# A change to a kernel

A Trainium2 kernel in raw Bass. Each change is traced through the code before it is run; then its result is given, and at the end why.

## The kernel

This version passes the check below. Parts that the changes do not touch are left out, as marked.

~~~python
from contextlib import ExitStack
import concourse.bass as bass
from concourse import mybir
FP32 = mybir.dt.float32
BF16 = mybir.dt.bfloat16
I32 = mybir.dt.int32
U32 = mybir.dt.uint32
ALU = mybir.AluOpType
ACT = mybir.ActivationFunctionType
AX = mybir.AxisListType
NB, NT, C = 4, 256, 128
H, D = 16, 8
P = 128
TT = NT // P
# ... lines 15 to 17 left out
VW = 32
NTERM = 6
SR = NTERM * D
# ... lines 21 to 25 left out
NTILE = NB * TT + E - 1
LN_EPS = 1e-5
MASKED = -1e30
ROW = C + 1
REGION = NB * NT
NMORE = NTILE - E
PARKED = NMORE + 1
OUTS = 4
BLANK_PIECES, BLANK_ROWS = 4, 9
WARMING = {"nm1": 15, "x2T": 2, "lg": 6, "rk": 4}
AT_ONCE = 2
AT_START = (5, 1, 14)
# ... lines 38 to 69 stand in the diff
    B.tr3.3 B.sc4.3 W.v3.0 W.v4.0 B.x2T.2 B.sh3.3 B.tr4.3 B.sc5.3 B.sh4.3 B.lg.2 B.tr5.3 W.v5.0 B.sc6.3 B.sh5.3
    B.tr6.3 B.sc7.3 B.pv0.3 B.sh6.3 B.tr7.3 B.rk.2 B.sh7.3 B.nm0.3 B.pv1.3 B.nm1.3 B.ln2.3 B.x2T.3 B.lg.3 B.rk.3
""")
A_FILLS = {"A1.qkv": ("qkv0", "qkv1"), "A1.qkT": ("qkT",), "A2.pv1": ("pv0",), "A2.nm0": ("norm0",), "A2.k2T": ("k2T",),
           "A2.pv3": ("pv1",), "A2.nm1": ("norm1",), "A2.oT": ("oT",), "A2.proj": ("proj",), "A2.x1T": ("x1T",),
           "A2.q2T": ("q2T",), "A1.shT0": ("shiftT0",), "A1.shT1": ("shiftT1",)}
B_FILLS = {"B.v": ("v",), **{f"B.tr{q}": (f"tr{q}",) for q in range(NQB)}, "B.pv0": ("pv0",), "B.pv1": ("pv1",),
           "B.nm0": ("norm0",), "B.nm1": ("norm1",), "B.x2T": ("x2T",), "B.lg": ("logits",), "B.rk": ("ranks",)}
def fills(table):
    return [(b, f) for stage, step, b in ORDER for f in table.get(f"{stage}.{step}", ())]
IN_A = {use: n + 1 for n, use in enumerate(fills(A_FILLS))}
IN_B = {use: n + 1 for n, use in enumerate(fills(B_FILLS))}
SCORES = [(name, b, int(step[len(name):])) for stage, step, b in ORDER for name in (step.rstrip("0123456789"),)
          if (stage, name) in (("A1", "d"), ("A2", "st"))]
# ... lines 84 to 86 left out
def pace_points():
    points, last = {}, None
    for stage, step, b in ORDER:
        name, index = step.rstrip("0123456789"), step[len(step.rstrip("0123456789")):]
        if stage == "W":
            points[step] = last
        elif (stage, step) in PACED_BY or (stage, name) in PACED_BY:
# ... lines 94 to 106 left out
def a_full(b, use):
    return IN_A[b, use]
def b_full(b, use):
    return IN_B[b, use]
def build(nc, x_rows, x_cols, ctx_cols, wqkv_t, temperature, wproj_t, proj_b, wq_t, bq, wk_t, bk, wv_t, bv,
          er_t, router_w, router_b, w1, b1_cols, w2, b2, out):
    ctx = ExitStack()
    with ctx:
# ... lines 115 to 132 left out
        before = sb("before", [P, P], BF16)
# ... lines 134 to 138 left out
        wqkv = sb("wqkv", [P, 3 * C])
# ... lines 140 to 155 left out
        xT = sb("xT", [P, NT])
        x_tok = sb("x_tok", [P, TT, C])
        xpb = sb("xpb", [P, TT, C])
        qkv = sb("qkv", [P, TT, 3 * C])
        sq = sb("sq", [P, 4, C], BF16)
        n2 = sb("n2", [P, 4])
        n2c = sb("n2c", [P, 4])
        rn = sb("rn", [P, 4])
        qkT = sb("qkT", [P, 2, NT])
        restA = sb("restA", [P, 2, NT])
        qkn = restA[:, :, :].rearrange("p w t -> p (w t)").rearrange("p (t w d h) -> p t w d h", t=TT, w=2, d=D)
        SpA = sb("SpA", [P, 3, 2, NT], BF16)
        V1 = sb("V1", [P, TT, H, VW])
        QS0 = sb("QS0", [P, H, NT], BF16)
        KS0 = sb("KS0", [P, H // 2, NT], BF16)
# ... lines 171 to 182 left out
        st1 = sb("st1", [P, TT, 6])
# ... lines 184 to 187 left out
        x1T = sb("x1T", [P, NT])
# ... lines 189 to 192 left out
        V2 = sb("V2", [P, TT, H, VW])
# ... lines 194 to 214 left out
        st2 = sb("st2", [P, TT, 6])
# ... lines 216 to 219 left out
        x2T = sb("x2T", [P, NT])
# ... lines 221 to 256 left out
        blank = w1_sb[:, 3:5, :].rearrange("p e t -> p (e t)")[:, 0:BLANK_ROWS * ROW].rearrange("p (r c) -> p r c", c=ROW)
        flatP1 = P1[:, :, :, :, :].rearrange("p g k h q -> p (g k h q)")
        flatP2b = P2b[:, :, :, :].rearrange("p k h q -> p (k h q)")
        PICKS = 3 * H * SR
        picks = flatP2b[:, 0:PICKS].bitcast(BF16)
        pick_q, pick_k = (picks[:, i * PICKS:(i + 1) * PICKS].rearrange("p (w j m) -> p w j m", w=3, m=2 * SR) for i in range(2))
# ... lines 263 to 266 left out
        K_BLOCKS = ((0, 2, 5, 1), (1, 0, 6, 5), (2, 1, 2, 1))
        def picked_blocks(table, part, g, first, past, step):
            blocks = table[:, part, :, g * SR:(g + 1) * SR].rearrange("p j (k d) -> p j k d", d=D)[:, :, first:past:step, :]
            of_heads = identb[:, :].rearrange("p (d g j) -> p g j d", g=2, d=D)[:, g, :, :]
            return blocks, of_heads.unsqueeze(2).broadcast_to(blocks.shape)
        odd_rows = sb("odd_rows", [P, 1])
# ... lines 273 to 281 left out
        xg, = rooms(KZr, ((NTILE, ROW),))
        act_, xgT, y, res3, early_rows, slot_no, at_slot, xb2 = rooms(flatP1, ((2, F), (2, P), (OUTS, C), (2, C), (AT_ONCE, ROW), (AT_ONCE, P), (AT_ONCE * TT, P), (2, C)))
# ... lines 284 to 289 left out
        st3 = sb("st3", [P, 2, 6])
        mv3 = sb("mv3", [P, 2, 2])
        ve3 = sb("ve3", [P, 2])
        rs3 = sb("rs3", [P, 2])
        token = sb("token", [P, NTILE], I32)
        SA = pb("SA", [P, 2, 512])
        MA = pb("MA", [P, 512])
        SB = pb("SB", [P, 4, 512])
# ... lines 298 to 309 stand in the diff
            "oh_ok", "slot_ok", "row_known", "te_ok", "scat", "bias_in", "more_cols_ok", "more_in0", "more_in1", "more_in2", "more_in3", "more_in4", "more_in5", "more_in6", "xb2_ok",
            "early_in", "slot_no_ok", "at_slot_ok", "xg_in0", "xg_in1", "xg_in2", "xg_in3", "xgT_full", "xgT_ok", "gate_full", "up_full", "sg_ok", "act_ok", "down_full", "res3_ok", "st3_ok", "mv3_ok",
            "ve3_ok", "rs3_ok", "x3_ok", "o_out0", "o_out1", "o_out2", "o_out3",
        )}
        block = ctx.enter_context(nc.Block())
        def scattered(b):
            return 16 * BLANK_PIECES + 16 * TT * b
        def wait(eng, name, value):
            if not (value <= 0):
                eng.wait_ge(s[name], value)
        def turns(steps):
            for stage, step, b in ORDER:
                name, index = step.rstrip("0123456789"), step[len(step.rstrip("0123456789")):]
# ... lines 323 to 331 left out
            return next(g_ for g_ in XG_GROUPS if g_[1] <= j < g_[2])
        def wait_rows(eng, j):
            name, first, past = group_of(j)
            wait(eng, name, 16 * (past - first))
        @block.sync
        def _(sp):
# ... lines 338 to 344 stand in the diff
            load(rb_row[:, :], router_b.partition_broadcast(P), "c_in")
            load(bq_col[:, :], bq.unsqueeze(1), "c_in")
            load(bk_col[:, :], bk.unsqueeze(1), "c_in")
            load(wproj[:, :], wproj_t, "w_in")
            load(wq[:, :], wq_t, "w_in")
            load(wk[:, :], wk_t, "w_in")
            load(wv[:, :], wv_t, "w_in")
            load(wr[:, :], router_w, "w_in")
            load(er[:, :], er_t, "er_in")
            load(bias_cols[:, :, :], b1_cols, "bias_in")
            Q_ROWS = (((0, 3, 0),), ((5, 1, 1),), ((3, 2, 1),))
            K_ROWS = (((2, 3, 0),), ((5, 1, 1),), ((0, 2, 1),))
            def write_parts(dst, Sp, which, rows, name):
                for at, n, first in rows:
                    src = Sp[:, 0, which, :].unsqueeze(1).broadcast_to([P, n, NT]) if n == 3 else Sp[:, first:first + n, which, :]
                    load(dst[which, at:at + n].rearrange("w p t -> p w t"), src, name)
            def stack(parts, which):
                return parts[which].rearrange("w (d h) t -> (w d) h t", h=H)
            def half_stack(parts, which, g):
                return parts[which].rearrange("w (d g j) t -> g (w d) j t", g=2, j=H // 2)[g]
            def next_x(b):
                if b + 1 < NB:
                    sp.wait_ge(s["ma_full"], a_full(b, "qkv1"))
# ... lines 368 to 372 left out
            def q_k_out(b):
                if b == 0:
                    return
                wait(sp, "qs_in", (b - 1) * 64)
                for part in range(3):
                    sp.wait_ge(s["spa_ok"], 3 * b + part + 1)
# ... lines 379 to 382 left out
            def q_k_in(b):
# ... lines 384 to 386 left out
                sp.wait_ge(s["pa_out"], b * 96)
# ... lines 388 to 392 left out
            def shift_rows(b, a):
                sp.wait_ge(s["ma_free"], a_full(b, f"shiftT{a}"))
# ... lines 395 to 400 left out
            def residual_in(b):
                wait(sp, "xpb_ok", b)
# ... lines 403 to 407 left out
            def cross_keys(b):
                wait(sp, "kz_in", b * 32)
                for part in range(3):
                    sp.wait_ge(s["spk_ok"], 3 * b + part + 1)
# ... lines 412 to 420 left out
            def cross_queries(b):
                wait(sp, "qz_in", b * 32)
                wait(sp, "qh_in", b * 32)
                for part in range(3):
                    sp.wait_ge(s["spq_ok"], 3 * b + part + 1)
# ... lines 426 to 443 left out
            sp.wait_ge(s["sc_full"], NQB * (NB - 1))
            load(b2_row[:, :, :].rearrange("p e c -> p (e c)"), b2.rearrange("e c -> (e c)").partition_broadcast(P), "bias_in")
            sp.wait_ge(s["ma_full"], a_full(NB - 1, "pv1"))
            sp.wait_ge(s["scat"], scattered(NB - 1))
            for e in range(AT_ONCE):
                load(early_rows[:, e, :], sorted_x[e * REGION:e * REGION + SLOTS, :], "early_in")
            sp.wait_ge(s["scat"], scattered(NB))
            for e in range(E):
                load(xg[:, e, :], sorted_x[e * REGION:e * REGION + SLOTS, :], group_of(e)[0])
            sp.wait_ge(s["st_full"], 16 * NB)
            sp.wait_ge(s["sc_full"], NQB * NB)
# ... lines 455 to 459 left out
            def more_weights(d):
                e = sp.value_load(tile_e[0:1, d:d + 1], min_val=0, max_val=E - 1)
                load(more_w1[d], one(w1[bass.ds(e, 1)]), f"more_in{d}")
                load(more_w2[d], one(w2[bass.ds(e, 1)]), f"more_in{d}")
                load(more_b2[:, d, :], one(b2[bass.ds(e, 1), :]).partition_broadcast(P), f"more_in{d}")
# ... lines 465 to 473 left out
        def _(pool):
            n = [0]
            def link(ins):
                ins.then_inc(s["pchain"], 1)
                n[0] += 1
                pool.wait_ge(s["pchain"], n[0])
            g = nc.gpsimd
            link(g.memset(half[:, :], -0.5))
            link(g.memset(ident[:, :], 0.0))
            g.affine_select(out=ident[:, :], in_=ident[:, :], compare_op=ALU.not_equal, fill=1.0,
# ... lines 484 to 502 stand in the diff
                    wait(pool, *pace_point(step))
            def blank_store(b, k):
                paced(f"bl{k}")
                pool.dma_start(store[k], blank.rearrange("p r c -> p (r c)").unsqueeze(1).broadcast_to(store[k].shape)).then_inc(s["scat"], 16)
            def picks_of_both(b, k):
                paced(f"pk{k}")
                link(g.memset(wide_picks.bitcast(U32), 0))
                of_heads = identb[:, :].rearrange("p (d h) -> p h d", h=H)
                for part, first, past, step in ((0, 0, 3, 1), (1, 3, 6, 2), (2, 4, 5, 1)):
                    for at in (0, 64):
                        blocks = pick_both[:, part, :, at:at + SR].rearrange("p h (k d) -> p h k d", d=D)[:, :, first:past:step, :]
                        link(g.tensor_copy(blocks, of_heads.unsqueeze(2).broadcast_to(blocks.shape)))
                pool.sem_inc(s["both_ok"], 1)
# ... lines 516 to 522 left out
            def down_weights(b, e):
                paced(f"v{e}")
                if e < 6:
                    pool.wait_ge(s["st_full"], 16 * NB)
                pool.dma_start(w2_sb[:, e, :, :], w2[e]).then_inc(s["bigw"], 16)
            def late_constants(b):
# ... lines 529 to 531 left out
                link(g.affine_select(out=before[:, :], in_=before[:, :], compare_op=ALU.is_gt, fill=0.0,
                                     base=0, pattern=[[1, P]], channel_multiplier=-1))
                link(g.iota(x2[:, :, C], pattern=[[P, TT]], base=-NT, channel_multiplier=1, allow_small_or_imprecise_dtypes=True))
                link(g.iota(expert_row[:, :], pattern=[[REGION, E]], base=0, channel_multiplier=0, allow_small_or_imprecise_dtypes=True))
                link(g.iota(iota_e[:, :], pattern=[[1, E]], base=-E, channel_multiplier=0, allow_small_or_imprecise_dtypes=True))
                link(g.iota(iota_t[:, :], pattern=[[1, NMORE]], base=0, channel_multiplier=0, allow_small_or_imprecise_dtypes=True))
                g.iota(iota_c[:, :], pattern=[[SLOTS, NTK - 1]], base=SLOTS, channel_multiplier=0, allow_small_or_imprecise_dtypes=True).then_inc(s["consts"], 1)
            def words(tile):
                return tile[:, :, :].rearrange("p h t -> p (h t)").bitcast(U32)
            def second_stacks():
                link(g.memset(words(QS1), 0))
                link(g.memset(words(KS1), 0))
                g.memset(words(KS1[96:97, :, :]), 0x3F803F80).then_inc(s["stack_fill"], 1)
                pool.wait_ge(s["stack_fill"], 1)
            def cross_key_rows():
                link(g.memset(words(KZ), 0))
                link(g.memset(words(QH0), 0))
                g.memset(words(KS2), 0).then_inc(s["kz_fill"], 1)
                pool.wait_ge(s["kz_fill"], 1)
            def constants(b, k):
                if k == 5:
# ... lines 553 to 559 stand in the diff
                        for blk, w in enumerate((1, 2, 0, 0, 0, 1)):
                            pool.dma_start(ErS[half_ + D * blk:half_ + D * blk + D, at:at + NT], er_parts[:, w, :]).then_inc(s["er_stacked"], 16)
                        pool.dma_start(ErS[half_ + SR:half_ + SR + 1, NT + at:NT + at + 140], er_mask[:, NT:NT + 140]).then_inc(s["er_stacked"], 16)
# ... lines 563 to 568 stand in the diff
                if b > 0:
                    wait(pool, "ma_free", a_full(b - 1, "proj"))
                g.tensor_tensor(out=xpb[:, :, :], in0=x_tok[:, :, :],
                                in1=pbias[:, :].unsqueeze(1).broadcast_to([P, TT, C]), op=ALU.add).then_inc(s["xpb_ok"], 1)
            def root2(b, _):
                if b == NB - 1:
                    pool.wait_ge(s["ma_full"], a_full(b, "pv1"))
                    g.iota(slot_no[:, :, :], pattern=[[REGION, AT_ONCE], [1, P]], base=0, channel_multiplier=0, allow_small_or_imprecise_dtypes=True)\
                        .then_inc(s["slot_no_ok"], 1)
                    pool.wait_ge(s["slot_no_ok"], 1)
                root(rs2[:, :], ve2[:, :], "ve2_ok", "rs2_ok", b + 1)
            def scatter_rows(b):
                if b == NB - 1:
                    pool.wait_ge(s["early_in"], 16 * AT_ONCE)
                pool.wait_ge(s["slot_ok"], b + 1)
                for i in range(TT):
                    pool.indirect_dma_start(out=sorted_x, out_offset=bass.IndirectOffsetOnAxis(ap=slot[:, i:i + 1], axis=0),
# ... lines 586 to 592 stand in the diff
                ("B", "rk"): scatter_rows, ("W", "bl"): blank_store, ("W", "u"): up_weights, ("W", "pk"): picks_of_both, ("W", "v"): down_weights,
            })
            def root3(j, par):
                pool.wait_ge(s["ve3_ok"], j + 1)
                g.tensor_tensor(out=rs3[:, par:par + 1], in0=ve3[:, par:par + 1], in1=half[:, 0:1], op=ALU.pow).then_inc(s["rs3_ok"], 1)
            def rows_home(j, par):
                pool.wait_ge(s["x3_ok"], j + 1)
                pool.indirect_dma_start(out=out.rearrange("b t c -> (b t) c"),
                                        out_offset=bass.IndirectOffsetOnAxis(ap=token[:, j:j + 1], axis=0),
                                        in_=y[:, j % OUTS, :], in_offset=None, bounds_check=NB * NT - 1, oob_is_err=False)\
# ... lines 603 to 612 left out
        def _(act):
# ... lines 614 to 616 left out
            def a_out(b, use, dst, src):
                wait(act, "ma_full", a_full(b, use))
                copy(dst, src).then_inc(s["ma_free"], 1)
            def b_out(b, use, dst, src):
                wait(act, "mb_full", b_full(b, use))
                copy(dst, src).then_inc(s["mb_free"], 1)
# ... lines 623 to 628 stand in the diff
                    for k in range(2):
                        ins = a.activation(sq[:, 2 * i + k, :], qkv[:, i, k * C:(k + 1) * C], ACT.Square,
                                           accum_out=n2[:, 2 * i + k:2 * i + k + 1])
                ins.then_inc(s["n2_ok"], 1)
            def qkT_out(b):
                wait(act, "spa_ok", 3 * b)
                a_out(b, "qkT", qkT[:, :, :], MA[:, :].rearrange("p (w t) -> p w t", w=2))
            def stacked(b, hp):
                if hp == 0:
                    act.wait_ge(s["stack0_fill"], 1)
                    act.wait_ge(s["odd_ok"], 1)
                act.wait_ge(s["ex_full"], hp + 1)
                room = SB[:, hp % 4, :]
                copy(QS0[0:SR, column_a(0, hp), :], room[0:SR, 0:NT])
                a.activation(QS0[0:2 * SR, column_a(1, hp), :], room[0:2 * SR, 0:NT], ACT.Copy, scale=odd_rows[0:2 * SR, :])
                copy(KS0[0:2 * SR, hp, :], room[0:2 * SR, NT:2 * NT]).then_inc(s["ex_out"], 1)
# ... lines 645 to 650 stand in the diff
                wait(act, f"m_out{a}", b * 16)
                a_out(b, f"shiftT{a}", nmT[:, a, :], MAb[0:TT * H // 2, 0:P])
            def exp1(b, u):
                hp, kt = divmod(u, 2)
                grp, i = divmod(hp, 2)
                act.wait_ge(s["st_full"], b * 16 + u + 1)
                if u == 8:
                    act.wait_ge(s["ma_full"], a_full(b, "pv0"))
                a.activation(P1[:, grp % 2, kt, 2 * i:2 * i + 2, :].rearrange("p h t -> p (h t)"),
                             SA[:, bank_a("st", b, u), :], ACT.Exp).then_inc(s["exp1"], 1)
            def weighed1(b, grp):
                if grp % 2:
                    a_out(b, f"pv{grp // 2}", OT1[:, :], MA[:, :])
            def first_heads(b, n):
# ... lines 665 to 668 left out
                copy(to[0:SR, :, 0:64:2], room[0:SR, :, 0:64:2])
                copy(to[64:64 + SR, :, 1:64:2], room[64:64 + SR, :, 1:64:2]).then_inc(s["first_ok"], 1)
            def rough(qb):
                return Sm if qb in (2, 3) else Sb
            def copy_scores(b, qb):
# ... lines 674 to 682 left out
                copy(rough(qb)[:, qb % 2, :], SB[:, banks_b(qb)[0], :]).then_inc(s["copied"], 1)
            def exp2(b, qb):
                act.wait_ge(s["shifted"], b * NQB + qb + 1)
                qs, at = slice(QB * (qb % 4), QB * (qb % 4) + QB), banks_b(qb)[0]
                if qb < 4:
                    a.activation(P2a[:, :, qs], SB[:, at, :].rearrange("p (h q) -> p h q", h=H), ACT.Exp)\
                        .then_inc(s["exp2"], 1)
                else:
                    a.activation(P2b[:, :, :, qs].rearrange("p k h q -> p (k h) q"),
                                 SB[:, at:at + 2, :].rearrange("p k (h q) -> p (k h) q", h=H), ACT.Exp).then_inc(s["exp2"], 1)
            def cross_query_rows(b, k):
# ... lines 694 to 699 stand in the diff
                for g in range(2):
                    blocks, of_heads = picked_blocks(pick_q, part, g, begin, past, step)
                    ins = copy(blocks, of_heads)
            ins.then_inc(s["pick_q_ok"], 1)
            turns({
                ("A1", "qkv"): qkv_out, ("A1", "qkT"): qkT_out, ("A1", "ex"): stacked, ("A1", "vcp"): values, ("A1", "shT"): shifts, ("A1", "k"): cross_query_rows,
                ("A2", "st"): exp1, ("A2", "pv"): weighed1,
                ("A2", "oT"): lambda b: a_out(b, "oT", O1T[:, :], MA[:, 0:NT]),
                ("A2", "x1T"): lambda b: a_out(b, "x1T", x1T[:, :], MA[:, 0:NT]),
                ("B", "gt"): first_heads, ("B", "sc"): copy_scores, ("B", "sh"): exp2,
                ("B", "pv"): lambda b, qt: b_out(b, f"pv{qt}", OT2[:, :], MB[:, :]),
                ("B", "x2T"): lambda b: b_out(b, "x2T", x2T[:, :], MB[:, 0:NT]),
# ... lines 712 to 715 left out
            def rows_out(j, par):
                wait(act, "up_full", j - 1)
                act.wait_ge(s["xgT_full"], j + 1)
                copy(xgT[:, par, :], (MA, MB)[par][:, 0:P]).then_inc(s["xgT_ok"], 1)
# ... lines 720 to 737 left out
        def _(dve):
            v = nc.vector
            n = [0]
            def link(ins):
                ins.then_inc(s["dchain"], 1)
                n[0] += 1
                dve.wait_ge(s["dchain"], n[0])
            def part_ok(ins, name, number):
                ins.then_inc(s[name], 1)
                wait(dve, name, number)
            def words(tile):
                return tile[:, :, :].rearrange("p h t -> p (h t)").bitcast(U32)
            TWO_ONES = 0x3F803F80
            v.memset(early[:, :], 0.0).then_inc(s["fill"], 1)
            v.memset(two_ones[:, :].bitcast(U32), TWO_ONES).then_inc(s["pattern_ok"], 1)
# ... lines 753 to 763 stand in the diff
            def value_ones(values_, name):
                link(v.memset(values_[:, :, :, :], 0.0))
                v.memset(values_[:, :, :, D:D + 1], 1.0).then_inc(s[name], 1)
            def split_er():
                link(v.memset(ErS[:, :].bitcast(U32), 0))
                link(v.memset(er_mask[:, :], MASKED))
# ... lines 770 to 775 left out
            def later_query_rows():
                v.memset(words(QZ), TWO_ONES).then_inc(s["qz_fill"], 1)
            def small_constants():
                link(v.memset(parity[:, :], 0.0))
                link(v.memset(parity[0:64, 0:NT:2], 1.0))
                link(v.memset(parity[64:128, 1:NT:2], 1.0))
                v.memset(ones_b[:, :], 1.0).then_inc(s["fill"], 1)
                dve.wait_ge(s["consts"], 2)
                link(v.memset(cnt[:, :], 0.0))
                for one_ in sums:
                    ins = v.memset(one_[:, :], 0.0)
# ... lines 787 to 794 stand in the diff
                part_ok(v.tensor_copy(p[1], rest), ready, 3 * b + 2)
                v.tensor_tensor(out=p[2], in0=rest, in1=p[1], op=ALU.subtract).then_inc(s[ready], 1)
            def layer_norm(b, r, st, mv, ve, rs, dst, ntiles, ve_ok, rs_ok, done):
                for t in range(ntiles):
                    link(v.bn_stats(st[:, t, :], r[:, t, :]))
                v.memset(pad[:, :], 0.0)
                for t in range(ntiles):
                    ins = v.bn_aggr(mv[:, t, :], st[:, t, :])
                link(ins)
                v.tensor_scalar(ve[:, :], mv[:, :, 1], LN_EPS, None, ALU.add).then_inc(s[ve_ok], 1)
                wait(dve, rs_ok, b + 1)
                for t in range(ntiles):
                    ins = v.tensor_scalar(dst[:, t, 0:C], r[:, t, :], mv[:, t, 0:1], rs[:, t:t + 1], ALU.subtract, ALU.mult)
                ins.then_inc(s[done], 1)
            def normalise(box, rden, dst):
# ... lines 810 to 821 stand in the diff
                                           in1=trow[:, :, :].rearrange("p d h -> p h d"), op0=ALU.mult, op1=ALU.mult)
                    ins = v.tensor_scalar(qkn[:, i, 1, :, :].rearrange("p d h -> p h d"),
                                          qkv[:, i, C:2 * C].rearrange("p (h d) -> p h d", d=D),
                                          rn[:, 2 * i + 1:2 * i + 2], None, ALU.mult)
                ins.then_inc(s["qkn_ok"], 1)
            def split_q_k(b):
                dve.wait_ge(s["ma_free"], a_full(b, "qkT"))
                if b == 1:
                    dve.wait_ge(s["ex_full"], H // 2)
                if b > 1:
                    wait(dve, "pa_out", (b - 1) * 96)
                split([SpA[:, k, :, :] for k in range(3)], qkT[:, :, :], restA[:, :, :], "spa_ok", b)
# ... lines 834 to 838 left out
            def norm1(b, pair):
                dve.wait_ge(s["ma_full"], a_full(b, f"norm{pair}"))
                normalise(MA[:, :].rearrange("p (q h w) -> p q h w", q=TT, w=VW), rden1[:, :, :],
                          O1[:, :, 64 * pair:64 * pair + 64].rearrange("p q (h d) -> p q h d", d=D)).then_inc(s["ma_free"], 1)
            def residual1(b):
                dve.wait_ge(s["ma_full"], a_full(b, "proj"))
                dve.wait_ge(s["xpb_ok"], b + 1)
                v.tensor_tensor(out=res1[:, :, :], in0=MA[:, 0:NT].rearrange("p (t c) -> p t c", t=TT), in1=xpb[:, :, :],
                                op=ALU.add).then_inc(s["ma_free"], 1)
            def ln1(b, _):
                dve.wait_ge(s["ma_free"], a_full(b, "proj"))
                layer_norm(b, res1, st1, mv1, ve1, rs1, x1s[b % 2], TT, "ve1_ok", "rs1_ok", "x1_ok")
            def keys2(b):
                if b == 0:
                    dve.wait_ge(s["c_in"], 16 * 5)
                dve.wait_ge(s["ma_full"], a_full(b, "k2T"))
                v.tensor_scalar(qk2T[:, 1, :], MA[:, 0:NT], bk_col[:, :], None, ALU.add).then_inc(s["ma_free"], 1)
                dve.wait_ge(s["ma_free"], a_full(b, "k2T"))
                wait(dve, "pk_out", b * 48)
                split([SpB[:, k, 1, :] for k in range(3)], qk2T[:, 1, :], restB[:, 1, :], "spk_ok", b)
            def queries2(b):
                if b == 0:
                    dve.wait_ge(s["c_in"], 16 * 5)
                dve.wait_ge(s["ma_full"], a_full(b, "q2T"))
                v.tensor_scalar(qk2T[:, 0, :], MA[:, 0:NT], bq_col[:, :], float(D) ** -0.5, ALU.add, ALU.mult)\
                    .then_inc(s["ma_free"], 1)
                dve.wait_ge(s["ma_free"], a_full(b, "q2T"))
# ... lines 866 to 872 left out
            def one_half(b, q):
                z = Zs[b % 2][:, :, q]
                v.tensor_tensor(out=z, in0=z, in1=parity[:, q].unsqueeze(1).broadcast_to([P, H, q.stop - q.start]), op=ALU.mult).then_inc(s["z_ok"], 1)
            def last_heads(b, n):
# ... lines 877 to 881 left out
                v.tensor_copy(to[64:64 + SR, :, 1:64:2], room[64:64 + SR, :, 1:64:2]).then_inc(s["last_ok"], 1)
# ... lines 883 to 903 left out
            def ln2(b, _):
# ... lines 905 to 937 left out
            dve.sem_inc(s["mb_free"], 1)
# ... lines 939 to 941 left out
                ("B", "v"): values2, ("B", "gt"): last_heads, ("B", "build"): first_queries, ("B", "rest"): other_queries, ("B", "sc"): max_tiles, ("B", "tr"): maxima2, ("B", "nm"): norm2,
# ... lines 943 to 953 left out
            v.scalar_tensor_tensor(out=tile_row[:, :], in0=iota_t[:, :], scalar=float(SLOTS), in1=skipped[:, :],
                                   op0=ALU.mult, op1=ALU.add).then_inc(s["row_known"], 1)
# ... lines 956 to 967 left out
            def glu(j, par):
                wait(dve, "down_full", j - 1)
                dve.wait_ge(s["up_full"], j + 1)
                for k in range(F // P):
                    q = slice(k * P, (k + 1) * P)
                    dve.wait_ge(s["sg_ok"], j * (F // P) + k + 1)
                    ins = v.scalar_tensor_tensor(out=act_[:, par, q], in0=UP[par][0][:, q], scalar=column(j, k),
                                                 in1=sg[:, par, q], op0=ALU.add, op1=ALU.mult)
                ins.then_inc(s["act_ok"], 1)
# ... lines 977 to 982 left out
            def residual3(j, par):
# ... lines 984 to 986 left out
                v.tensor_tensor(out=res3[:, par, :], in0=SB[:, 2 + par, 0:C], in1=xb2[:, par, :], op=ALU.add).then_inc(s["res3_ok"], 1)
                dve.wait_ge(s["res3_ok"], j + 1)
                v.bn_stats(st3[:, par, :], res3[:, par, :]).then_inc(s["st3_ok"], 1)
                dve.wait_ge(s["st3_ok"], j + 1)
                v.memset(pad[:, :], 0.0)
                v.bn_aggr(mv3[:, par, :], st3[:, par, :]).then_inc(s["mv3_ok"], 1)
                dve.wait_ge(s["mv3_ok"], j + 1)
                v.tensor_scalar(ve3[:, par:par + 1], mv3[:, par, 1:2], LN_EPS, None, ALU.add).then_inc(s["ve3_ok"], 1)
            def norm3(j, par):
                wait(dve, f"o_out{j % OUTS}", 16 * (j // OUTS))
                dve.wait_ge(s["rs3_ok"], j + 1)
                name, first, past = group_of(j)
# ... lines 999 to 1018 left out
        def _(pe):
            mm = nc.tensor.matmul
            def tr(dst, src, idn):
                return nc.tensor.transpose(dst, src, idn)
            def a_box(b, use):
                wait(pe, "ma_free", a_full(b, use) - 1)
            def b_box(b, use):
                wait(pe, "mb_free", b_full(b, use))
            def stay_busy(n):
                for _ in range(n):
                    mm(SB[:, 3, :], identb[:, :], identb[:, :].unsqueeze(1).broadcast_to([P, 4, P]), start=True, stop=True)
            def project_x(b):
                if b == 0:
                    stay_busy(AT_START[0])
# ... lines 1033 to 1040 stand in the diff
                pe.wait_ge(s["qkn_ok"], b + 1)
                a_box(b, "qkT")
                for w in range(2):
                    for i in range(TT):
                        last = tr(MA[:, w * NT + i * P:w * NT + (i + 1) * P], qkn[:, i, w, :, :].rearrange("p d h -> p (d h)"), ident[:, :])
                last.then_inc(s["ma_full"], 1)
            def stack_heads(b, hp):
                wait(pe, "ex_out", hp - 3)
                if hp == 0:
                    pe.wait_ge(s["pick_q_ok"], 1)
                    pe.wait_ge(s["pick_k_ok"], 1)
                room = SB[:, hp % 4, :]
                for part in range(3):
                    if hp == 0:
                        pe.wait_ge(s["spa_ok"], part + 1)
                    for which, table in ((0, pick_q), (1, pick_k)):
                        last = mm(room[0:2 * SR, which * NT:(which + 1) * NT], table[:, part, hp, :], SpA[:, part, which, :],
                                  start=(part == 0 and which == 0), stop=(part == 2 and which == 1), skip_group_check=True)
# ... lines 1059 to 1065 left out
            def scores1(b, u):
# ... lines 1067 to 1069 left out
                if b > 0 and u == 0:
                    pe.wait_ge(s["qs_in"], b * 64)
# ... lines 1072 to 1076 left out
            def transpose_shifts(b, a):
                pe.wait_ge(s["negm1_ok"], b * 16 + 8 * a + 8)
                a_box(b, f"shiftT{a}")
                tr(MAb[0:TT * H // 2, 0:P], negm1[:, a, :, :, :].rearrange("p q g j -> p (q g j)"), identb[:, :]).then_inc(s["ma_full"], 1)
            def scores_t(b, u):
# ... lines 1082 to 1085 left out
                mm(SA[:, bank, :], KSs[b % 2][:, hp, kt * P:(kt + 1) * P], QSs[b % 2][:, column_a(0, hp):column_a(1, hp) + 1:4, :], start=True, stop=True).then_inc(s["st_full"], 1)
            def weigh1(b, grp):
                if grp == 0:
                    pe.wait_ge(s["v1_ok"], b + 1)
# ... lines 1090 to 1097 left out
                if grp % 2:
                    last.then_inc(s["ma_full"], 1)
            def transpose_o(b, pair):
# ... lines 1101 to 1105 left out
                last.then_inc(s["ma_full"], 1)
# ... lines 1107 to 1110 left out
            def o_to_cols(b):
                a_box(b, "oT")
                transpose_rows(O1).then_inc(s["ma_full"], 1)
            def project_o(b):
# ... lines 1115 to 1117 left out
                last.then_inc(s["ma_full"], 1)
            def x1_to_cols(b):
                pe.wait_ge(s["x1_ok"], b + 1)
                a_box(b, "x1T")
                transpose_rows(x1s[b % 2]).then_inc(s["ma_full"], 1)
            def project_q2(b):
                a_box(b, "q2T")
                mm(MA[:, 0:NT], wq[:, :], x1T[:, :], start=True, stop=True).then_inc(s["ma_full"], 1)
            def project_k2(b):
                pe.wait_ge(s["cT_in"], b * 16 + 16)
                a_box(b, "k2T")
                mm(MA[:, 0:NT], wk[:, :], cT[:, :], start=True, stop=True).then_inc(s["ma_full"], 1)
# ... lines 1130 to 1134 left out
            def stack_queries(b, n):
                if n == 0:
                    pe.wait_ge(s["both_ok"], 1)
                    pe.wait_ge(s["exp1"], 16 * NB)
# ... lines 1139 to 1141 left out
                for part in range(3):
                    if n == 0:
                        pe.wait_ge(s["spq_ok"], 3 * b + part + 1)
# ... lines 1145 to 1150 left out
            def scores2(b, qb):
                if qb == 0:
                    cross_constants(b)
                    pe.wait_ge(s["kz_in"], b * 32 + (64 if b == NB - 1 else 32))
# ... lines 1155 to 1161 left out
                if b == NB - 1 and qb == 4:
                    pe.wait_ge(s["z_ok"], 2 * NB - 1)
# ... lines 1164 to 1234 left out
            def cross_constants(b):
                if b == 0:
                    pe.wait_ge(s["fill"], 3)
                    pe.wait_ge(s["er_stacked"], 16 * 14)
            def first_weights(b):
                if b == 0:
                    pe.wait_ge(s["w_in"], 16 * 5)
                    pe.wait_ge(s["fill"], 1)
                    pe.wait_ge(s["stack0_fill"], 1)
            def keep_busy(b, step):
                if b == NB - 1:
                    pe.wait_ge(s["ma_free"], len(IN_A))
# ... lines 1247 to 1361 left out
~~~

## The check

Each version is built for the chip and then run in the instruction-level simulator with its race detector on. The run must end, and the outputs must be finite and agree with the reference within bounds. A version can fail by a data race, a semaphore race, a deadlock, NaN or inf, wrong values, a read of memory that it has not written, or a refusal by the build. The simulator fills memory that was never written with NaN and refuses most reads of bytes that still belong to an earlier tile. The race detector takes semaphore waits and drains, with what follows from them, as order. Queue order serves between TensorE's matmuls and transposes, except in the row-tile case below; on another engine it does not order a compute instruction's write after an earlier compute instruction's read, whatever the distance. It also counts as data races, when nothing orders them, two engines on one PSUM bank and 32-partition quadrant, reads included; two matmuls from different row tiles of one tiling mode into one bank and quadrant; and two Pool instructions in which different Q7 cores both read or both write the same 16 partitions, the cores being counted from each operand's start partition. A wait on an engine's compute instruction covers its earlier compute instructions. Most reads of SBUF or PSUM bytes last written under another tensor's name are refused, padding included.

## Change 1, to the kernel above

~~~diff
--- before.py
+++ after.py
@@ -38,32 +38,32 @@
 def steps_of(text):
     return tuple((stage, step, int(batch)) for stage, step, batch in (x.split(".") for x in text.split()))
 ORDER = steps_of("""
-    A1.qkv.0 A1.vcp.0 A1.k1.1 A1.qkn.0 W.bl0.0 W.bl1.0 W.bl2.0 W.bl3.0 A1.qkT.0 A1.k5.0 A1.k2.0 A1.qkv.1 A1.ex0.0
-    A1.ex1.0 A1.d0.0 A1.d1.0 A1.ex2.0 A1.ex3.0 A2.cx.0 A1.d2.0 A1.d3.0 A2.xpb.0 A1.d4.0 A1.d5.0 A1.ex4.0 A1.d6.0
-    A1.d7.0 A1.ex5.0 A1.d8.0 A1.d9.0 A1.shT0.0 A1.shin0.0 A1.ex6.0 A1.d10.0 A1.d11.0 A1.ex7.0 A1.d12.0 A1.d13.0
-    W.v6.0 A1.d14.0 A1.d15.0 A1.shT1.0 A1.qkn.1 A2.st0.0 A1.k4.0 A2.st1.0 A1.qkT.1 A2.st2.0 A2.st3.0 A2.st4.0
-    A2.st5.0 A1.k6.0 A2.st6.0 A2.st7.0 A1.qsin.1 A2.pv0.0 A2.pv1.0 A2.st8.0 A2.st9.0 A2.k2T.0 A2.st10.0 A2.st11.0
-    A2.nm0.0 A2.st12.0 A1.k3.1 A2.st13.0 A2.st14.0 W.u0.0 A2.st15.0 A2.pv2.0 A2.pv3.0 A1.d0.1 A1.d1.1 A1.d2.1
-    A1.d3.1 A2.nm1.0 A1.d4.1 A1.vcp.1 A1.d5.1 A2.oT.0 A1.d6.1 A2.proj.0 A1.d7.1 A2.ln1.0 A1.k0.1 B.v.0 A1.qkv.2
-    A1.shT0.1 A1.shin0.1 A2.x1T.0 A2.q2T.0 A1.d8.1 A1.d9.1 A1.d10.1 A1.d11.1 A1.d12.1 A1.d13.1 A1.d14.1 A1.d15.1
-    A1.qkn.2 A2.st0.1 A2.st1.1 A1.shT1.1 A1.shin1.1 B.build.0 A2.st2.1 A2.st3.1 A2.st4.1 A2.st5.1 A2.st6.1 A1.qkT.2
-    A2.st7.1 B.rest.0 A2.pv0.1 A2.pv1.1 A2.st8.1 A2.cx.1 B.sc0.0 A2.nm0.1 A2.st9.1 A2.st10.1 B.tr0.0 B.sc1.0
-    A2.st11.1 A2.st12.1 W.u1.0 W.v7.0 B.sc2.0 A1.qsin.2 B.tr1.0 A2.xpb.1 A2.st13.1 A2.st14.1 A2.k2T.1 A2.st15.1
-    B.sc3.0 B.tr2.0 B.sh0.0 A2.pv2.1 A2.pv3.1 B.sh1.0 A1.d0.2 B.tr3.0 A1.d1.2 A2.nm1.1 A1.d2.2 B.sc4.0 B.sh2.0
-    A2.oT.1 B.sh3.0 A1.d3.2 B.tr4.0 A2.proj.1 A2.ln1.1 B.sc5.0 B.pv0.0 A1.d4.2 A2.x1T.1 A1.d5.2 B.sh4.0 B.nm0.0
-    A2.q2T.1 A1.d6.2 A1.d7.2 B.tr5.0 A1.vcp.2 A1.qkv.3 B.sc6.0 B.sh5.0 A1.d8.2 A1.d9.2 B.tr6.0 A1.qkn.3 B.sc7.0
-    A1.d10.2 B.sh6.0 A1.shT0.2 A1.shin0.2 B.tr7.0 A1.d11.2 A1.d12.2 A2.xpb.2 B.sh7.0 A1.d13.2 A1.d14.2 B.build.1
-    B.pv1.0 A1.d15.2 A2.st0.2 B.nm1.0 A2.st1.2 A2.st2.2 B.ln2.0 B.v.1 A2.st3.2 W.u2.0 A1.shT1.2 A1.shin1.2 B.sc0.1
-    B.rest.1 A2.st4.2 A2.st5.2 A2.pv0.2 A2.st6.2 B.x2T.0 A2.st7.2 B.sc1.1 A2.cx.2 B.lg.0 A2.pv1.2 B.tr0.1 B.sc2.1
-    B.tr1.1 A2.st8.2 A2.st9.2 B.sh0.1 B.rk.0 A1.qkT.3 B.sh1.1 B.sc3.1 B.tr2.1 A2.nm0.2 A2.st10.2 B.sc4.1 A1.qsin.3
-    A2.st11.2 A2.st12.2 B.tr3.1 W.u3.0 A2.k2T.2 W.pk0.0 A2.st13.2 B.sh2.1 W.u4.0 A2.st14.2 B.sh3.1 A2.st15.2 B.tr4.1
-    A2.pv2.2 B.sc5.1 A2.pv3.2 B.sh4.1 B.tr5.1 A2.nm1.2 A1.d0.3 A1.d1.3 A2.oT.2 A1.d2.3 A2.proj.2 A2.ln1.2 B.sc6.1
-    B.sh5.1 B.pv0.1 A1.d3.3 A1.d4.3 A2.x1T.2 B.nm0.1 A2.q2T.2 A1.d5.3 B.tr6.1 A1.d6.3 A1.vcp.3 B.sc7.1 A1.d7.3
-    B.tr7.1 A1.d8.3 B.sh6.1 A1.d9.3 B.sh7.1 A1.d10.3 A1.shT0.3 A1.shin0.3 A1.d11.3 A1.d12.3 B.pv1.1 A1.d13.3
-    A1.d14.3 B.v.2 B.build.2 B.nm1.1 B.rest.2 A1.d15.3 B.sc0.2 B.sc1.2 B.tr0.2 A2.st0.3 B.sc2.2 A2.st1.3 B.tr1.2
-    A2.st2.3 B.sc3.2 B.tr2.2 B.sh0.2 B.sh1.2 B.ln2.1 A2.st3.3 B.tr3.2 A1.shT1.3 A1.shin1.3 A2.st4.3 B.sc4.2 A2.st5.3
-    A2.pv0.3 B.x2T.1 A2.st6.3 A2.st7.3 B.lg.1 B.sh2.2 B.sh3.2 B.tr4.2 A2.st8.3 A2.st9.3 A2.xpb.3 A2.pv1.3 B.rk.1
-    B.sc5.2 A2.st10.3 B.pv0.2 A2.cx.3 A2.nm0.3 B.sh4.2 B.tr5.2 A2.k2T.3 A2.st11.3 A2.st12.3 B.sh5.2 B.sc6.2
+    A1.qkv.0 A1.qkn.0 A1.k1.1 A1.k7.0 W.bl0.0 W.bl1.0 W.bl2.0 W.bl3.0 A1.qkT.0 A1.vcp.0 A1.k0.0 A1.k4.0 A1.k6.0
+    A1.k5.0 A1.k2.0 A1.ex0.0 A1.ex1.0 A1.d0.0 A1.d1.0 A1.ex2.0 A1.ex3.0 A1.qkv.1 A2.cx.0 A1.d2.0 A1.d3.0 A2.xpb.0
+    A1.d4.0 A1.d5.0 A1.ex4.0 A1.d6.0 A1.d7.0 A1.ex5.0 A1.d8.0 A1.d9.0 A1.shT0.0 A1.shin0.0 A1.ex6.0 A1.d10.0
+    A1.d11.0 A1.ex7.0 A1.d12.0 A1.d13.0 W.v6.0 A1.d14.0 A1.d15.0 A1.shT1.0 A1.qkn.1 A2.st0.0 A2.st1.0 A1.qkT.1
+    A2.st2.0 A2.st3.0 A2.st4.0 A2.st5.0 A2.st6.0 A2.st7.0 A1.qsin.1 A2.pv0.0 A2.pv1.0 A2.st8.0 A2.st9.0 A2.k2T.0
+    A2.st10.0 A2.st11.0 A2.nm0.0 A2.st12.0 A1.k3.1 A2.st13.0 A2.st14.0 W.u0.0 A2.st15.0 A2.pv2.0 A2.pv3.0 A1.d0.1
+    A1.d1.1 A1.d2.1 A1.d3.1 A2.nm1.0 A1.d4.1 A1.vcp.1 A1.d5.1 A2.oT.0 A1.d6.1 A2.proj.0 A1.d7.1 A2.ln1.0 A1.k8.1
+    B.v.0 A1.qkv.2 A1.shT0.1 A1.shin0.1 A2.x1T.0 A2.q2T.0 A1.d8.1 A1.d9.1 A1.d10.1 A1.d11.1 A1.d12.1 A1.d13.1
+    A1.d14.1 A1.d15.1 A1.qkn.2 A2.st0.1 A2.st1.1 A1.shT1.1 A1.shin1.1 B.build.0 A2.st2.1 A2.st3.1 A2.st4.1 A2.st5.1
+    A2.st6.1 A1.qkT.2 A2.st7.1 B.rest.0 A2.pv0.1 A2.pv1.1 A2.st8.1 A2.cx.1 B.sc0.0 A2.nm0.1 A2.st9.1 A2.st10.1
+    B.tr0.0 B.sc1.0 A2.st11.1 A2.st12.1 W.u1.0 W.v7.0 B.sc2.0 A1.qsin.2 B.tr1.0 A2.xpb.1 A2.st13.1 A2.st14.1
+    A2.k2T.1 A2.st15.1 B.sc3.0 B.tr2.0 B.sh0.0 A2.pv2.1 A2.pv3.1 B.sh1.0 A1.d0.2 B.tr3.0 A1.d1.2 A2.nm1.1 A1.d2.2
+    B.sc4.0 B.sh2.0 A2.oT.1 B.sh3.0 A1.d3.2 B.tr4.0 A2.proj.1 A2.ln1.1 B.sc5.0 B.pv0.0 A1.d4.2 A2.x1T.1 A1.d5.2
+    B.sh4.0 B.nm0.0 A2.q2T.1 A1.d6.2 A1.d7.2 B.tr5.0 A1.vcp.2 A1.qkv.3 B.sc6.0 B.sh5.0 A1.d8.2 A1.d9.2 B.tr6.0
+    A1.qkn.3 B.sc7.0 A1.d10.2 B.sh6.0 A1.shT0.2 A1.shin0.2 B.tr7.0 A1.d11.2 A1.d12.2 A2.xpb.2 B.sh7.0 A1.d13.2
+    A1.d14.2 B.build.1 B.pv1.0 A1.d15.2 A2.st0.2 B.nm1.0 A2.st1.2 A2.st2.2 B.ln2.0 B.v.1 A2.st3.2 W.u2.0 A1.shT1.2
+    A1.shin1.2 B.sc0.1 B.rest.1 A2.st4.2 A2.st5.2 A2.pv0.2 A2.st6.2 B.x2T.0 A2.st7.2 B.sc1.1 A2.cx.2 B.lg.0 A2.pv1.2
+    B.tr0.1 B.sc2.1 B.tr1.1 A2.st8.2 A2.st9.2 B.sh0.1 B.rk.0 A1.qkT.3 B.sh1.1 B.sc3.1 B.tr2.1 A2.nm0.2 A2.st10.2
+    B.sc4.1 A1.qsin.3 A2.st11.2 A2.st12.2 B.tr3.1 W.u3.0 A2.k2T.2 W.pk0.0 A2.st13.2 B.sh2.1 W.u4.0 A2.st14.2 B.sh3.1
+    A2.st15.2 B.tr4.1 A2.pv2.2 B.sc5.1 A2.pv3.2 B.sh4.1 B.tr5.1 A2.nm1.2 A1.d0.3 A1.d1.3 A2.oT.2 A1.d2.3 A2.proj.2
+    A2.ln1.2 B.sc6.1 B.sh5.1 B.pv0.1 A1.d3.3 A1.d4.3 A2.x1T.2 B.nm0.1 A2.q2T.2 A1.d5.3 B.tr6.1 A1.d6.3 A1.vcp.3
+    B.sc7.1 A1.d7.3 B.tr7.1 A1.d8.3 B.sh6.1 A1.d9.3 B.sh7.1 A1.d10.3 A1.shT0.3 A1.shin0.3 A1.d11.3 A1.d12.3 B.pv1.1
+    A1.d13.3 A1.d14.3 B.v.2 B.build.2 B.nm1.1 B.rest.2 A1.d15.3 B.sc0.2 B.sc1.2 B.tr0.2 A2.st0.3 B.sc2.2 A2.st1.3
+    B.tr1.2 A2.st2.3 B.sc3.2 B.tr2.2 B.sh0.2 B.sh1.2 B.ln2.1 A2.st3.3 B.tr3.2 A1.shT1.3 A1.shin1.3 A2.st4.3 B.sc4.2
+    A2.st5.3 A2.pv0.3 B.x2T.1 A2.st6.3 A2.st7.3 B.lg.1 B.sh2.2 B.sh3.2 B.tr4.2 A2.st8.3 A2.st9.3 A2.xpb.3 A2.pv1.3
+    B.rk.1 B.sc5.2 A2.st10.3 B.pv0.2 A2.cx.3 A2.nm0.3 B.sh4.2 B.tr5.2 A2.k2T.3 A2.st11.3 A2.st12.3 B.sh5.2 B.sc6.2
     A2.st13.3 A2.st14.3 A2.pv2.3 A2.st15.3 W.v0.0 B.tr6.2 B.sc7.2 W.v1.0 A2.pv3.3 B.nm0.2 B.sh6.2 A2.nm1.3 B.tr7.2
     A2.oT.3 B.sh7.2 A2.proj.3 B.pv1.2 A2.ln1.3 W.v2.0 A2.x1T.3 B.nm1.2 A2.q2T.3 B.v.3 B.gt0.3 B.sc0.3 B.ln2.2
     B.gt1.3 B.tr0.3 B.sc1.3 B.sc2.3 B.sh0.3 W.u5.0 W.u6.0 B.rest.3 B.tr1.3 W.u7.0 B.sc3.3 B.tr2.3 B.sh1.3 B.sh2.3
@@ -298,12 +298,13 @@
         MB = pb("MB", [P, 512])
         MAb = MA[:, :].bitcast(BF16)
         MBb = MB[:, :].bitcast(BF16)
+        FIRST = SB[:, 2, :]
         UP = ([SA[:, 0, :], SA[:, 1, :]], [SB[:, 0, :], SB[:, 1, :]])
         s = {n: sem(n) for n in (
             "wqkv_in", "w_in", "temp_in", "c_in", "er_in", "fill", "stack0_fill", "picks_clear", "pick_q_ok", "pick_k_ok", "odd_ok", "ex_full", "ex_out", "v1_fill", "ident_ok", "consts", "er_split", "er_stacked", "bigw",
             "dchain", "pchain",
             "ma_full", "ma_free", "mb_full", "mb_free",
-            "xT_in", "xtok_in", "n2_ok", "n2c_ok", "rn_ok", "qkn_ok", "v1_ok", "xpb_ok", "spa_ok", "pa_out", "qs_in",
+            "xT_in", "tile1_ok", "xtok_in", "n2_ok", "n2c_ok", "rn_ok", "qkn_ok", "v1_ok", "xpb_ok", "spa_ok", "pa_out", "qs_in",
             "stack_fill", "sa_full", "negm1_ok", "m_out0", "m_out1", "m_in0", "m_in1", "st_full", "exp1", "ve1_ok", "rs1_ok", "x1_ok",
             "cT_in", "spk_ok", "spq_ok", "pk_out", "pq_out", "pattern_ok", "z_fill", "qz_fill", "kz_fill", "qh_fill", "kz_in", "qh_in", "qz_in", "z_ok", "both_ok", "gt_full0", "gt_full1", "first_ok", "last_ok", "sc_full", "copied", "maxed", "shifted",
             "exp2", "ve2_ok", "rs2_ok", "x2_ok",
@@ -338,7 +339,6 @@
             def load(dst, src, name):
                 sp.dma_start(dst, src).then_inc(s[name], 16)
             load(xT[:, :], x_cols[0], "xT_in")
-            load(wqkv[:, :], wqkv_t, "wqkv_in")
             load(temp[:, :], temperature.partition_broadcast(P), "temp_in")
             load(pbias[:, :], proj_b.partition_broadcast(P), "c_in")
             load(bv_row[:, :], bv.partition_broadcast(P), "c_in")
@@ -484,19 +484,20 @@
                             base=0, pattern=[[-1, P]], channel_multiplier=1).then_inc(s["ident_ok"], 1)
             pool.wait_ge(s["ident_ok"], 1)
             g.tensor_copy(identb[:, :], ident[:, :]).then_inc(s["consts"], 1)
-            link(g.memset(QS0[:, :, :].rearrange("p h t -> p (h t)").bitcast(U32), 0))
-            link(g.memset(KS0[:, :, :].rearrange("p h t -> p (h t)").bitcast(U32), 0))
-            g.memset(KS0[96:97, :, :].rearrange("p h t -> p (h t)").bitcast(U32), 0x3F803F80).then_inc(s["stack0_fill"], 1)
-            pool.wait_ge(s["stack0_fill"], 1)
-            link(g.memset(odd_rows[:, :], 1.0))
-            g.affine_select(out=odd_rows[:, :], in_=odd_rows[:, :], compare_op=ALU.is_gt, fill=0.0,
-                            base=1 - SR, pattern=[[0, 1]], channel_multiplier=1).then_inc(s["odd_ok"], 1)
-            pool.wait_ge(s["odd_ok"], 1)
             link(g.memset(V1[:, :, :, :], 0.0))
             g.memset(V1[:, :, :, D:D + 1], 1.0).then_inc(s["v1_fill"], 1)
             pool.wait_ge(s["v1_fill"], 1)
-            link(g.memset(blank, 0.0))
-            link(g.iota(blank[:, :, C:ROW], pattern=[[0, BLANK_ROWS], [0, 1]], base=NB * NT, channel_multiplier=1, allow_small_or_imprecise_dtypes=True))
+            link(g.memset(QS0[:, :, :].rearrange("p h t -> p (h t)").bitcast(U32), 0))
+            link(g.memset(KS0[:, :, :].rearrange("p h t -> p (h t)").bitcast(U32), 0))
+            def first_fills():
+                g.memset(KS0[96:97, :, :].rearrange("p h t -> p (h t)").bitcast(U32), 0x3F803F80).then_inc(s["stack0_fill"], 1)
+                pool.wait_ge(s["stack0_fill"], 1)
+                link(g.memset(odd_rows[:, :], 1.0))
+                g.affine_select(out=odd_rows[:, :], in_=odd_rows[:, :], compare_op=ALU.is_gt, fill=0.0,
+                                base=1 - SR, pattern=[[0, 1]], channel_multiplier=1).then_inc(s["odd_ok"], 1)
+                pool.wait_ge(s["odd_ok"], 1)
+                link(g.memset(blank, 0.0))
+                link(g.iota(blank[:, :, C:ROW], pattern=[[0, BLANK_ROWS], [0, 1]], base=NB * NT, channel_multiplier=1, allow_small_or_imprecise_dtypes=True))
             store = sorted_x.rearrange("(p k m r) c -> k p m (r c)", p=P, k=BLANK_PIECES, r=BLANK_ROWS)
             def paced(step):
                 if pace_point(step):
@@ -553,7 +554,7 @@
                     second_stacks()
                 if k == 2:
                     cross_key_rows()
-                if k == 0:
+                if k == 8:
                     g.memset(words(QH1), 0).then_inc(s["qh_fill"], 1)
                     pool.wait_ge(s["er_split"], 1)
                     for half_, at in ((0, 0), (64, 1)):
@@ -563,6 +564,14 @@
             def root(dst, src, needs, ready, count):
                 wait(pool, needs, count)
                 g.tensor_tensor(out=dst, in0=src, in1=half[:, 0:src.shape[1]], op=ALU.pow).then_inc(s[ready], 1)
+            def root_norms(b):
+                if b > 0:
+                    root(rn[:, :], n2c[:, :], "n2c_ok", "rn_ok", TT + b)
+                    return
+                for i in range(TT):
+                    root(rn[:, 2 * i:2 * i + 2], n2c[:, 2 * i:2 * i + 2], "n2c_ok", "rn_ok", i + 1)
+                pool.wait_ge(s["rn_ok"], TT)
+                first_fills()
             def add_bias(b):
                 pool.wait_ge(s["xtok_in"], b * 16 + 16)
                 pool.wait_ge(s["c_in"], 16 * 5)
@@ -586,7 +595,7 @@
                                             in_=x2[:, i, :], in_offset=None).then_inc(s["scat"], 16)
             turns({
                 ("A1", "qkT"): late_constants, ("A1", "k"): constants,
-                ("A1", "qkn"): lambda b: root(rn[:, :], n2c[:, :], "n2c_ok", "rn_ok", b + 1),
+                ("A1", "qkn"): root_norms,
                 ("A2", "xpb"): add_bias,
                 ("A2", "ln"): lambda b, _: root(rs1[:, :], ve1[:, :], "ve1_ok", "rs1_ok", b + 1),
                 ("B", "ln"): root2,
@@ -623,6 +632,13 @@
             def qkv_out(b):
                 wait(act, "qkn_ok", b)
                 wait(act, "v1_ok", b)
+                if b == 0:
+                    act.wait_ge(s["ma_full"], a_full(b, "qkv0"))
+                    for k in range(2):
+                        ins = a.activation(sq[:, k, :], MA[:, k * C:(k + 1) * C], ACT.Square, accum_out=n2[:, k:k + 1])
+                    ins.then_inc(s["n2_ok"], 1)
+                    a_out(b, "qkv0", qkv[:, 0, :], MA[:, 0:3 * C])
+                    return
                 for i in range(TT):
                     a_out(b, f"qkv{i}", qkv[:, i, :], MA[:, 0:3 * C])
                     act.wait_ge(s["ma_free"], a_full(b, f"qkv{i}"))
@@ -645,6 +661,7 @@
             def values(b):
                 if b == 0:
                     act.wait_ge(s["v1_fill"], 1)
+                    act.wait_ge(s["ma_free"], a_full(b, "qkv1"))
                 a.activation(V1[:, :, :, 0:D], qkv[:, :, 2 * C:3 * C].rearrange("p t (h d) -> p t h d", d=D), ACT.Copy)\
                     .then_inc(s["v1_ok"], 1)
             def shifts(b, a):
@@ -694,6 +711,7 @@
                 if k == 1:
                     act.wait_ge(s["pattern_ok"], 1)
                     copy(Z[:, :, :].rearrange("p h t -> p (h t)").bitcast(FP32), two_ones[:, :].broadcast_to([P, H * NT // 2])).then_inc(s["z_fill"], 1)
+            a.dma_start(wqkv[:, :], wqkv_t).then_inc(s["wqkv_in"], 16)
             act.wait_ge(s["picks_clear"], 1)
             act.wait_ge(s["consts"], 1)
             for part, begin, past, step in Q_BLOCKS:
@@ -753,11 +771,13 @@
             v.memset(picks.bitcast(U32), 0).then_inc(s["picks_clear"], 1)
             dve.wait_ge(s["picks_clear"], 1)
             dve.wait_ge(s["consts"], 1)
-            for part, begin, past, step in K_BLOCKS:
-                for g in range(2):
-                    blocks, of_heads = picked_blocks(pick_k, part, g, begin, past, step)
-                    ins = v.tensor_copy(blocks, of_heads)
-            ins.then_inc(s["pick_k_ok"], 1)
+            def pick_keys(parts):
+                for part, begin, past, step in parts:
+                    for g in range(2):
+                        blocks, of_heads = picked_blocks(pick_k, part, g, begin, past, step)
+                        ins = v.tensor_copy(blocks, of_heads)
+                return ins
+            pick_keys(K_BLOCKS[0:2])
             dve.wait_ge(s["temp_in"], 16)
             link(v.reciprocal(temp[:, :], temp[:, :]))
             link(v.tensor_scalar(trow[:, :, :], temp[:, :].unsqueeze(1).broadcast_to([P, D, H]), 1.0 / D, None, ALU.mult))
@@ -787,8 +807,8 @@
                 link(ins)
                 link(v.tensor_copy(start[:, :], expert_row[:, :]))
             def constants(b, k):
-                if k not in (1, 2, 5):
-                    {0: split_er, 3: small_constants, 4: lambda: value_ones(V2, "fill"), 6: later_query_rows}[k]()
+                if k not in (1, 2, 5, 8):
+                    {7: lambda: pick_keys(K_BLOCKS[2:3]).then_inc(s["pick_k_ok"], 1), 0: split_er, 3: small_constants, 4: lambda: value_ones(V2, "fill"), 6: later_query_rows}[k]()
             def split(p, whole, rest, ready, b):
                 part_ok(v.tensor_copy(p[0], whole), ready, 3 * b + 1)
                 link(v.tensor_tensor(out=rest, in0=whole, in1=p[0], op=ALU.subtract))
@@ -810,12 +830,33 @@
                 link(v.reciprocal(rden, box[:, :, :, D]))
                 return v.tensor_tensor(out=dst, in0=box[:, :, :, 0:D],
                                        in1=rden.unsqueeze(3).broadcast_to([P, box.shape[1], box.shape[2], D]), op=ALU.mult)
+            def first_norms():
+                dve.wait_ge(s["ma_full"], a_full(0, "qkv1"))
+                v.tensor_copy(qkv[:, 1, :], FIRST[:, 0:3 * C]).then_inc(s["tile1_ok"], 1)
+                wait(dve, "tile1_ok", 1)
+                dve.sem_inc(s["ma_free"], 1)
+                dve.wait_ge(s["n2_ok"], 1)
+                v.tensor_scalar(n2c[:, 0:2], n2[:, 0:2], 1e-24, None, ALU.max).then_inc(s["n2c_ok"], 1)
+                for k in range(2):
+                    half_ = qkv[:, 1, k * C:(k + 1) * C]
+                    ins = v.scalar_tensor_tensor(out=sq[:, 2 + k, :], in0=half_, scalar=1.0, in1=half_, op0=ALU.mult, op1=ALU.mult,
+                                                 accum_out=n2[:, 2 + k:3 + k])
+                link(ins)
+                v.tensor_scalar(n2c[:, 2:4], n2[:, 2:4], 1e-24, None, ALU.max).then_inc(s["n2c_ok"], 1)
             def clamp_norms(b):
+                if b == 0:
+                    first_norms()
+                    return
                 dve.wait_ge(s["n2_ok"], b + 1)
                 v.tensor_scalar(n2c[:, :], n2[:, :], 1e-24, None, ALU.max).then_inc(s["n2c_ok"], 1)
             def scale_q_k(b):
-                dve.wait_ge(s["rn_ok"], b + 1)
+                if b == 0:
+                    dve.wait_ge(s["ma_free"], a_full(b, "qkv1"))
+                else:
+                    dve.wait_ge(s["rn_ok"], TT + b)
                 for i in range(TT):
+                    if b == 0:
+                        dve.wait_ge(s["rn_ok"], i + 1)
                     v.scalar_tensor_tensor(out=qkn[:, i, 0, :, :].rearrange("p d h -> p h d"),
                                            in0=qkv[:, i, 0:C].rearrange("p (h d) -> p h d", d=D),
                                            scalar=rn[:, 2 * i:2 * i + 1],
@@ -1033,8 +1074,9 @@
                     pe.wait_ge(s["wqkv_in"], 16)
                 pe.wait_ge(s["xT_in"], b * 16 + 16)
                 for i in range(TT):
-                    a_box(b, f"qkv{i}")
-                    mm(MA[:, 0:3 * C], xT[:, i * P:(i + 1) * P], wqkv[:, :], start=True, stop=True).then_inc(s["ma_full"], 1)
+                    if b > 0:
+                        a_box(b, f"qkv{i}")
+                    mm((FIRST if b == 0 and i == 1 else MA)[:, 0:3 * C], xT[:, i * P:(i + 1) * P], wqkv[:, :], start=True, stop=True).then_inc(s["ma_full"], 1)
                     if b == 0:
                         stay_busy(AT_START[i + 1])
             def transpose_q_k(b):
~~~

### Trace

1. Hunks, in order.
- `ORDER`: batch 0 reordered. It now starts qkv.0, qkn.0, k1, k7, bl0-3, qkT.0, vcp.0, k0, k4, k6, k5, k2, ex0, ex1, d0, d1, ex2, ex3, qkv.1. The old `A1.k0.1` becomes `A1.k8.1`.
- `FIRST = SB[:, 2, :]`; new semaphore `tile1_ok`.
- The `wqkv` load leaves SP.
- Pool prologue: V1 fill first, then the QS0 and KS0 zeroing; the `KS0[96:97]` row, `odd_rows` and `blank` go into `first_fills`.
- Pool `constants`: k 0 becomes k 8.
- `root_norms`: two `rn` halves for b = 0, then `first_fills`; `n2c_ok` counted as TT + b.
- `qkv_out(0)`: Square from MA into `sq[:, 0:2]` and `n2[:, 0:2]`, then a copy of tile 0 only.
- `values(0)`: new wait `ma_free` ≥ 2.
- The `wqkv` DMA is issued from ACT.
- `pick_keys` split; the third block goes to step k7 with `pick_k_ok`.
- VectorE `constants`: k 7 added, k 8 skipped.
- `first_norms`, `clamp_norms`, `scale_q_k`: tile 1 from FIRST, `sq[:, 2:4]`, `n2[:, 2:4]`, `n2c`.
- `project_x`: no `a_box` for b = 0; tile 1 goes to FIRST.

2. `ma_full` and `ma_free` counts. IN_A gives qkv0.0 = 1, qkv1.0 = 2, qkT.0 = 3, then qkv0.1 = 4, qkv1.1 = 5, shiftT0.0 = 6. Before the change, each `ma_free` increment belonged to the one fill that the preceding `a_box` let through, so value n named one producer. Now PE issues both batch-0 matmuls without `a_box`. ScalarE raises `ma_free` with the copy in `a_out(b, "qkv0", ...)` after `ma_full` ≥ 1. VectorE raises it with `dve.sem_inc(s["ma_free"], 1)` after `ma_full` ≥ 2 and `tile1_ok` ≥ 1. Nothing orders these two: VectorE's wait on `n2_ok` comes after its increment, and that signal precedes ScalarE's copy. So value 1 is ambiguous.

3. Does anything wait on `ma_free` ≥ 1? The old waits of value 1 were `a_box(0, "qkv1")`, now under `if b > 0`, and `act.wait_ge(s["ma_free"], a_full(b, "qkv0"))` in `qkv_out`, now skipped by the `return`. The remaining early waits are `values(0)` ≥ 2, `scale_q_k(0)` ≥ 2 and `a_box(0, "qkT")` ≥ 2. The third increment is the qkT copy, which needs `ma_full` ≥ 3, which needs `ma_free` ≥ 2. Value 2 can therefore be reached only by these two increments together, in either order, and every such wait covers both the copy out of MA and the copy into `qkv[:, 1, :]`. No printed wait rests on the ambiguous value.

4. PSUM banks at the start. MA is its own bank; FIRST is SB bank 2; `stay_busy` writes SB bank 3. ScalarE reads MA alone until qkT; VectorE reads bank 2 while PE writes bank 3. The Trainium skill, "PSUM — Partial Sum Buffer", puts the collision at the same bank and quadrant, so these three streams are apart. 384 fp32 columns fit a 512-column bank, and `start=True` opens it. MA has no earlier user, so dropping `a_box` at i = 0 loses only a wait of value 0.

5. Who writes bank 2 next? `stack_heads(0, 2)`, room `SB[:, 2 % 4, :]`, whose `ex_out` wait is −1 and vanishes. It follows the qkT transposes on PE, which waited `ma_free` ≥ 2, and VectorE's increment came after `wait(dve, "tile1_ok", 1)`. The read of FIRST is finished by then. ScalarE's read of bank 2 in `stacked(0, 2)` waits `ex_full` ≥ 3, downstream of the same chain.

6. Norms for b = 0. ScalarE writes `n2[:, 0:2]`, signalling `n2_ok` = 1 on the second Square, which covers the first. VectorE clamps after that wait: `n2c_ok` = 1. Its two `scalar_tensor_tensor` read `qkv[:, 1, ...]` after `tile1_ok`, write `sq[:, 2:4]` and `n2[:, 2]`, `n2[:, 3]`, disjoint from ScalarE's columns; `link(ins)` precedes the read of `n2[:, 2:4]`; `n2c_ok` = 2. Both SBUF inputs start at partition 0. The Trainium skill, "VectorE: DVE Perf Modes", states that an op writing out its accumulator exists as a main instruction plus an accumulator read; the builder's handling of `accum_out` on this op is not printed and is not counted against the change.

7. Pool: i = 0 waits `n2c_ok` ≥ 1, `rn[:, 0:2]` with `half[:, 0:2]`, `rn_ok` = 1; i = 1 waits ≥ 2, `rn_ok` = 2. `half` was read at width 4 already. The two operate on disjoint columns with all operands from partition 0. For b = 1, 2, 3: `n2c_ok` reaches 3, 4, 5, matching TT + b; `rn_ok` reaches 3, 4, 5, matching `scale_q_k`. `n2_ok` gains one per batch, so b + 1 holds. The VectorE wiring of qkn lies in left-out lines.

8. Reuse at b = 1. `qkv_out(1)` waits `qkn_ok` ≥ 1 and `v1_ok` ≥ 1. `qkn_ok` sits on VectorE's last scale instruction and covers its earlier accesses to `sq`, `n2`, `qkv`. ScalarE's own Squares are covered through `n2_ok`, which VectorE waited on. VectorE's write of `n2c` for b = 1 follows its wait `rn_ok` ≥ 2, so Pool's reads are done. vcp.0 precedes qkv.1 on ScalarE, so the `v1_ok` wait can be met.

9. `first_fills` moved later. QS0 and KS0 memsets are linked before it; `KS0[96:97]` starts after that link. `blank` is linked before bl0, since qkn.0 precedes `W.bl0.0` on Pool. Could `stack0_fill` deadlock? `stacked` waits at ex0, long after. `first_weights(0)` waits `fill` ≥ 1 (VectorE prologue), `stack0_fill` and `w_in` ≥ 80; its call site is left out. The printed `project_x` begins with `stay_busy` and the `wqkv_in` wait and shows no such call, and `fill` and the stacks are not its operands.

10. Picks. `pick_k_ok` rises at k7 on the last copy and covers the four prologue copies; blocks are written after the `picks_clear` wait as before. k7 precedes qkT.0, and PE needs it at ex0.

11. k steps. VectorE runs `split_er` (k0), V2 fill (k4), QZ fill (k6) after `split_q_k(0)`. `er_split` is raised before Pool's wait at k8, which stands where k0 stood. `fill` still gains early, V2, `ones_b`: 3 in all, on one engine, in the same order. Pool ignores k 0, 4, 6, 7; ScalarE acts only on k 1. Whether ErS, `er_mask`, V2 or QZ share bytes with other rooms depends on left-out lines; V2 has its own `sb`. Lines 770 to 775 of `split_er`, which should hold its wait on `er_in`, are left out too; that load is issued by SP before any wait.

12. `a.dma_start(wqkv...)`: a plain fp32 load; the Trainium skill, "DMA: Bandwidth & Descriptors", names ACT as a hardware descriptor queue. `wqkv_in` keeps a single DMA, waited at 16.

13. qkv.1 moved after ex3: `a_box(1, "qkv0")` waits `ma_free` ≥ 3, the qkT.0 copy, earlier on ScalarE. `next_x(0)` waits `ma_full` ≥ 2, which covers both reads of `xT`. ScalarE meets ex0-3 before `qkv_out(1)`, in PE's order.

14. Weighing. No certain fault appears in the printed lines. The riskiest new item is the pair of unordered `ma_free` increments, with the later overwrite of bank 2; both are closed by `wait(pe, "ma_free", a_full(b, use) - 1)` at qkT.0, value 2, together with `wait(dve, "tile1_ok", 1)`. Remaining doubt lies with `accum_out` on VectorE and left-out aliasing. The forecast is a pass.

Verdict before the run: it passes the check (chance of passing: 66 in 100).

### Result

The version passed the check.

## Why change 1 passed

A near version failed with a data race:

~~~text
RaceCondition: Serialization hazard (Pool instruction with Q7 core 6 writing SBUF partitions 96-111 then Pool instruction with Q7 core 0 writing SBUF partitions 96-111): the earlier instruction is Pool instruction #15 and engine Pool is only synchronized with Pool instructions through #13 when the current instruction issues; two Q7 cores both reading, or both writing, the same 16 SBUF partitions at the same time can corrupt data and hang the Pool engine (seen on trn2 hardware). Make the Pool engine wait for the earlier instruction's completion before it issues the current one.
Earlier instruction:
[cut]
~~~

From that version to this one:

~~~diff
--- before.py
+++ after.py
@@ -571,4 +571,5 @@
                 for i in range(TT):
                     root(rn[:, 2 * i:2 * i + 2], n2c[:, 2 * i:2 * i + 2], "n2c_ok", "rn_ok", i + 1)
+                pool.wait_ge(s["rn_ok"], TT)
                 first_fills()
             def add_bias(b):
~~~

The tightest place is on Pool. `first_fills` opens with `g.memset(KS0[96:97, :, :]...)`. Before the change, that line followed the linked KS0 zeroing with nothing in between. Now two `root` calls stand between them; they write `rn` from partition 0 and are not linked.

The rule comes from the message and the check: two Pool instructions in which different Q7 cores write the same 16 partitions need a wait, whatever the tensors. Cores count from each operand's start partition. The memset writes partition 96 alone and starts there, so core 0 is counted as writing 96-111; a write starting at 0 gives those partitions to core 6. `pool.wait_ge(s["rn_ok"], TT)` waits for value 2, which needs both roots, before the memset issues.

The near version lacks only that line. The message is cut, but #13 is likely the KS0 zeroing, #15 likely the second `root`, and the current instruction likely the memset.

The Trainium skill, "GPSIMD Engine Reference", agrees that consecutive Pool instructions are no barrier between cores. The message reports the hazard as seen on trn2; this kernel on a chip is not run.

The trace in hindsight. The trace reached the pass without the deciding line. Step 9 cleared the `KS0[96:97]` memset by the earlier link ("starts after that link"). That link does not cover the two `root` writes issued after it, and `pool.wait_ge(s["rn_ok"], TT)` is never quoted. Step 14 ranked the `ma_free` pair as riskiest instead; steps 2, 3 and 5 close that risk with correct counts.

Steps 7 (qkn wiring), 9 (`first_weights` call site) and 11 (aliasing, `er_in` wait) rested on left-out lines. The result settles these and VectorE's `accum_out` for the build and the simulator only.

To carry over. When a Pool instruction that starts at a partition such as 96 is moved, check the Pool instructions now issued just before it, even on other tensors. Each of them in which a different core reads the same 16 partitions that the moved instruction reads, or writes the same 16 that it writes, needs a wait for its completion or an explicit drain before the moved instruction issues; a link further back does not cover it.
